# A change to a kernel

A Trainium2 kernel in raw Bass. Each change is traced through the code before it is run; then its result is given, and at the end why.

## The inputs

From the reference program:

~~~python
kernel_name = 'mk_hybrid_d2_jaxref_r8_12bae8'
~~~

The reference program's inputs, by name, type and shape:

~~~text
L0_attn_a_x: float32 [2, 512, 512]
L0_attn_a_w_q: float32 [512, 512]
L0_attn_a_w_k: float32 [512, 512]
L0_attn_a_w_v: float32 [512, 512]
L0_attn_a_w_o: float32 [512, 512]
L0_attn_b_W_in: float32 [2048, 512]
L0_attn_b_conv_w: float32 [1024, 4]
L0_attn_b_conv_b: float32 [1024]
L0_attn_b_W_x: float32 [64, 1024]
L0_attn_b_W_dt: float32 [1024, 32]
L0_attn_b_b_dt: float32 [1024]
L0_attn_b_A_log: float32 [1024, 16]
L0_attn_b_D: float32 [1024]
L0_attn_b_W_out: float32 [512, 1024]
L0_ffn_w_gate: float32 [1376, 512]
L0_ffn_b_gate: float32 [1376]
L0_ffn_w_up: float32 [1376, 512]
L0_ffn_b_up: float32 [1376]
L0_ffn_w_down: float32 [512, 1376]
L0_ffn_b_down: float32 [512]
L1_attn_a_wq: float32 [4096, 512]
L1_attn_a_wk: float32 [1024, 512]
L1_attn_a_wv: float32 [1024, 512]
L1_attn_a_wo: float32 [512, 4096]
L1_attn_b_w_gate: float32 [1376, 512]
L1_attn_b_w_up: float32 [1376, 512]
L1_attn_b_w_down: float32 [512, 1376]
L1_ffn_route_w: float32 [8, 512]
L1_ffn_A: float32 [8, 16, 512]
L1_ffn_Bw: float32 [8, 512, 16]
~~~

## The kernel

This version passes the check below. Parts that the changes do not touch are left out, as marked.

~~~python
from contextlib import ExitStack
import numpy as np
import concourse.bass as bass
from concourse import mybir
F32 = mybir.dt.float32
F32R = mybir.dt.float32r
I32 = mybir.dt.int32
BF16 = mybir.dt.bfloat16
ALU = mybir.AluOpType
ACT = mybir.ActivationFunctionType
AX = mybir.AxisListType
P = 128
B, L, H = 2, 512, 512
TT, HC = L // P, H // P
INTER = 1376
FK = -(-INTER // P)
D_IN, N_ST, R_DT, K_CONV = 1024, 16, 32, 4
DT = D_IN // P
A_HEADS, A_DK = 32, 16
# ... lines 20 to 23 left out
EW = E * R_LORA + E
A_QUADS = A_HEADS // 4
A_ROWS = 3 * A_DK
A_LAG = 6
A_SLOTS = 4
A_VW = 32
# ... lines 30 to 35 left out
HL = L // 2
QS = 8
NG = 4
# ... lines 39 to 45 stand in the diff
    names += [("gv", i) for i in range(2 * HC)] + [("gk", g) for g in range(G_KV)]
    names += [(w, h) for h in range(G_KV * G_REP) for w in ("gq", "go")]
    names += [(w, j, c) for j in range(len(TK_W)) for w in ("tg", "tu") for c in range(HC)]
    names += [("td", k) for k in range(FK)]
    return names
UNIT_AT = {n: i for i, n in enumerate(unit_names())}
def schedule():
    s = []
    def ffn(b):
        s = []
        for k in range(FK + 1):
            s += [("fproj", b, k), ("fmul", b, k)] if k < FK else []
            s += [("fdown", b, k - 1)] if k else []
        return s
    def scan(b):
        return [("scan", b, half, i, q) for half in range(2) for i in range(DT) for q in range(N_ST // QS)]
    def back(b):
        return [("mback", b, i) for i in range(DT + 1)]
    def front(b):
        return [("mproj", b), ("mssm", b), ("mturn", b)]
    def mix(a, c):
        out, done = [], 0
        for n, item in enumerate(a):
            out.append(item)
            want = (n + 1) * len(c) // len(a)
# ... lines 71 to 92 stand in the diff
        return [("fg", item[2]), ("fu", item[2])]
    if kind == "fdown":
        return [("fd", item[2])]
    if kind == "mproj":
        return [("mx", i) for i in range(DT)]
    if kind == "mback":
        i = item[2]
        return ([("mg", i)] if i < DT else []) + ([("mo", i - 1)] if i else [])
    if kind == "gqa":
        out = [("gv", i) for i in range(2 * HC)] + [("gk", 0), ("gq", 0), ("gq", 1)]
# ... lines 103 to 110 left out
    if kind == "topk":
        return [(w, j, c) for j in range(len(TK_W)) for w in ("tg", "tu") for c in range(HC)] + [("td", k) for k in range(FK)]
    return []
def scan_group(b, half, i, g):
    return ((2 * b + half) * DT + i) * (N_ST // NG) + g
def columns(widths):
    at, out = 0, {}
    for name, w in widths:
        out[name] = (at, at + w)
        at += w
    return out, at
# ... lines 122 to 128 stand in the diff
a_scores a_max a_max_split a_max_turned a_max_rows a_max_in_0 a_max_in_1 a_ones_in a_scores_T a_exp a_values a_quad_kept a_quad_turned a_normed o_turned o_hi o_lo a_out
f_gate f_up f_gated f_mul f_split f_acc
m_proj m_pad_zero m_pad m_conv m_silu m_ssm m_ssm_kept m_rms_in m_rms_sqrt m_rows m_turned m_rows_kept m_bc_out m_bc_in_0 m_bc_in_1
m_dt_pre m_dt_exp m_dt_ln m_dt_clip m_dt_sub m_dtx m_dA m_u m_h m_hc m_y m_y_kept
g_v g_v_kept g_k g_q g_swap g_cos g_rot g_roped g_q_high g_k_split g_q_split g_scores g_shift g_exp g_inv g_p g_turned g_pT_act g_pT_dve
# ... lines 134 to 136 left out
""".split()
def added_by_row(items):
    per = dict(attn_out=TT, gqa=TT * G_KV, lora=TT, topk=TT)
    total, done = 0, {}
    for it in items:
# ... lines 142 to 145 left out
        done[it[1]] = total if n else done.get(it[1], 0)
    return done
def hybrid_layers(nc, x_d, units_d, const_d, small_d, bdown_d, out_d):
    items = schedule()
    order = [u for it in items for u in item_units(it)]
    down_units = [u for u, name in enumerate(order) if name[0] in ("fd", "mo", "td")]
    row_done = added_by_row(items)
    first_unit, n = [], 0
    for it in items:
        first_unit.append(n)
        n += len(item_units(it))
    with ExitStack() as ctx:
        def sb(name, shape, dt=F32):
            return ctx.enter_context(nc.sbuf_tensor(name, shape, dt))
# ... lines 160 to 166 stand in the diff
        const = sb("const_sb", [P, CONST_W])
        small = sb("small_sb", [P, SMALL_W])
        bdown = sb("bdown", [P, H])
        ident_r = sb("ident_r", [P, P], F32R)
        mask_r = sb("mask_r", [P, P], F32R)
        ra_hi = sb("ra_hi", [P, HC * EW], F32R)
        ra_lo = sb("ra_lo", [P, HC * EW], F32R)
        negA = sb("negA", [P, DT * N_ST])
        eps = sb("eps", [P, 2])
        x = sb("x_sb", [P, B, TT, H])
        hT_hi = sb("hT_hi", [P, B, HC, L], F32R)
        hT_lo = sb("hT_lo", [P, B, HC, L], F32R)
# ... lines 179 to 183 left out
        sd = sb("sd", [P, TT])
# ... lines 185 to 191 left out
        def cut(stage, words, parts=1, dt=F32):
            at = cuts.get(stage, 0)
# ... lines 194 to 199 left out
        a_v = cut("a", TT * A_HEADS * A_VW, TT)
        a_q, a_k = cut("a", A_SLOTS * 1024, 2 * A_SLOTS, F32R), cut("a", A_SLOTS * 1024, 2 * A_SLOTS, F32R)
        a_hi, a_lo = a_q[:, 2 * A_SLOTS - 2:], a_k[:, 2 * A_SLOTS - 2:]
# ... lines 203 to 207 left out
        a_quad = cut("a", L)
# ... lines 209 to 223 left out
        g_v = cut("g", TT * 1024, TT)
# ... lines 225 to 247 left out
        l_whT = cut("l", L)
        l_eq, l_rank, l_hot = cut("l", TT * E, TT), cut("l", TT * E, TT), cut("l", TT * E, TT)
        l_max, l_first = cut("l", TT), cut("l", TT)
        ps = ctx.enter_context(nc.psum_tensor("ps", [P, 8, 512], F32))
        def col(name, lo=0, hi=None):
            a, b = (CONST if name in CONST else SMALL)[name]
            t = const if name in CONST else small
            return t[:, a + lo:(a + hi if hi is not None else b)]
# ... lines 256 to 262 stand in the diff
            def did(ins, sem=None):
                sem = step if sem is None else sem
                ins.then_inc(sem, 1)
                made[sem.name] = made.get(sem.name, 0) + 1
                eng.wait_ge(sem, made[sem.name])
            def go(ins, sem=None):
                sem = step if sem is None else sem
                ins.then_inc(sem, 1)
                made[sem.name] = made.get(sem.name, 0) + 1
            def own(sem, back):
                if made.get(sem.name, 0) > back:
                    eng.wait_ge(sem, made[sem.name] - back)
            def need(sem, k=1):
                seen[sem.name] = seen.get(sem.name, 0) + k
                eng.wait_ge(sem, seen[sem.name])
            def reuse(name, sem, depth=1, step=1):
                uses[name] = uses.get(name, 0) + 1
                if uses[name] > depth:
                    eng.wait_ge(sem, step * (uses[name] - depth))
# ... lines 282 to 287 left out
            return dict(did=did, go=go, own=own, need=need, reuse=reuse, f_reuse=f_reuse, skip_f=skip_f)
        block = ctx.enter_context(nc.Block())
# ... lines 290 to 296 stand in the diff
                while at["u"] < min(upto, len(order)):
                    u = at["u"]
                    if u >= RING_IN:
                        sp.wait_ge(s["unit_split"], u - RING_IN + 1)
                    sp.dma_start(w_in[:, u % RING_IN], units_d[UNIT_AT[order[u]]]).then_inc(unit_in[u % RING_IN], 16)
                    at["u"] += 1
            def load_bc(b, half, q):
                for r in (q * QS, q * QS + 4, N_ST + q * QS, N_ST + q * QS + 4):
                    sp.dma_start(m_bc[:, r:r + 4], bc_d[b, r:r + 4, half * HL:(half + 1) * HL].partition_broadcast(P))\
                        .then_inc(bc_in[q], 16)
            def load_quad(b, j):
                before = A_QUADS * b + j - A_SLOTS
# ... lines 309 to 345 stand in the diff
                        sp.dma_start(a_k[row:row + 2].bitcast(F32), a_quad[0:2].unsqueeze(1).broadcast_to([2, 2 * A_SLOTS, L]))\
                            .then_inc(s["a_ones_in"], 16)
                    for j in range(A_QUADS):
                        at_q = j % A_SLOTS * 2
                        c["need"](s["a_max_rows"])
                        for h in range(2):
                            row = h * 64 + A_ROWS
                            sp.dma_start(a_q[row:row + 2, at_q:at_q + 2].rearrange("p s t -> p (s t)").bitcast(F32),
                                         a_max_T[16 * h:16 * h + 16, j % 2]).then_inc(max_in[j % 2], 16)
                        if 1 <= j and j + A_SLOTS - 1 < A_QUADS:
                            load_quad(b, j + A_SLOTS - 1)
                elif it[0] == "mturn":
                    c["need"](s["m_rows_kept"])
                    sp.dma_start(bc_d[b], m_ssmT[R_DT:R_DT + 2 * N_ST, :]).then_inc(s["m_bc_out"], 16)
                    sp.wait_ge(s["m_bc_out"], 16 * (b + 1))
                    load_bc(b, 0, 0)
                    load_bc(b, 0, 1)
                elif it[0] == "scan" and it[2:] in ((0, DT - 1, 1), (1, 0, 0)):
                    load_units(first_unit[n] + RING_IN)
                    left = it[4] * QS // NG
                    sp.wait_ge(s["m_u"], (2 * b + 1) * DT * N_ST // NG - left)
                    sp.wait_ge(s["m_hc"], (2 * b + 1) * DT * N_ST // NG - left)
# ... lines 368 to 371 left out
            for b in range(B):
                sp.wait_ge(s["x_added"], row_done[b])
                sp.dma_start(out_d[b].rearrange("(t p) h -> p t h", p=P), x[:, b]).then_inc(s["x_out"], 16)
            sp.wait_ge(s["x_out"], 16 * B)
        @block.gpsimd
        def _(pool):
            c = counting(pool)
            need = c["need"]
            at, ropes = {"u": 0}, {"all": 0, "q": 0}
            pool.wait_ge(s["const_in"], 16)
# ... lines 382 to 388 left out
                    c["did"](nc.gpsimd.tensor_scalar(w_hi[:, r], raw, 1.0, 1.0, ALU.mult, ALU.mult), s["unit_hi"])
                    c["did"](nc.gpsimd.tensor_tensor(w_lo[:, r], raw, w_hi[:, r].bitcast(F32), ALU.subtract), s["unit_split"])
                    at["u"] += 1
            for n, it in enumerate(items):
# ... lines 393 to 396 left out
                        c["did"](nc.gpsimd.tensor_tensor(k_s[:, t], k_u[:, t], k_abs[:, t], ALU.mult), s["k_masked"])
                    split_units(first_unit[n] + len(item_units(it)))
                elif it[0] == "gqa":
                    names = item_units(it)
                    for k, name in enumerate(names):
# ... lines 402 to 406 left out
                        c["did"](nc.gpsimd.tensor_tensor(sw, sw, col("sin"), ALU.mult), s["g_rot"])
                        ropes["all"] += 1
                        if name[0] == "gq":
                            need(s["g_q_high"])
                            r = ropes["q"] % 2
                            c["did"](nc.gpsimd.tensor_tensor(g_q_lo[:, r], g_qk[:, r], g_q_hi[:, r].bitcast(F32), ALU.subtract), s["g_q_split"])
                            ropes["q"] += 1
                    split_units(first_unit[n] + len(names))
                else:
                    split_units(first_unit[n] + len(item_units(it)))
        @block.tensor
        def _(pe):
            c = counting(pe)
# ... lines 420 to 426 stand in the diff
                drains[sem.name] = drains.get(sem.name, 0) + 1
                drained[bank] = (sem, drains[sem.name])
                return ps[:, bank]
            def mm(out, lhsT, rhs, start, stop, sem=None):
                ins = T.matmul(out, lhsT, rhs, start=start, stop=stop)
                if sem is not None:
                    ins.then_inc(sem, 1)
                elif at["owed"]:
                    ins.then_inc(s["unit_used"], at["owed"])
                    at["owed"] = 0
            def mm3(out, lhi, llo, rhi, rlo, start, stop, sem=None):
                mm(out, llo, rhi, start, False)
                mm(out, lhi, rlo, False, False)
                mm(out, lhi, rhi, False, stop, sem)
            def turn(out, in_, sem=None):
                ins = T.transpose(out, in_, ident)
                if sem is not None:
                    ins.then_inc(sem, 1)
            def unit(name, ahead=0):
                u = at["u"] + ahead
                assert order[u] == name, (order[u], name)
                pe.wait_ge(s["unit_split"], u + 1)
                return w_hi[:, u % RING], w_lo[:, u % RING]
# ... lines 450 to 464 stand in the diff
                        k == 0, k == HC - 1, sem if k == HC - 1 else None)
            def turn_tiles(src, turned, drain):
                for k in range(HC):
# ... lines 468 to 483 stand in the diff
                if b == 0:
                    need(s["a_kept_ones"], 2 * TT)
                def maxima(k):
                    j, bank = k // TT - 1, 6 + (k // TT - 1) % 2
                    if k % TT == 0 and 0 <= j < A_QUADS:
                        need(s["a_max_split"])
                        turn(claim(bank, s["a_max_rows"])[0:32, 0:P], a_max_hl[:, j % 2].bitcast(F32), s["a_max_turned"])
                def scores(k, pair):
                    j, r = k // TT, k % TT
# ... lines 493 to 502 stand in the diff
                def scores_T(k, pair):
                    j, r = k // TT, k % TT
                    if not 0 <= k < TT * A_QUADS:
                        return
                    if k == 0 and pair == 0:
                        at["ones"] += 32
                        pe.wait_ge(s["a_ones_in"], at["ones"])
                    if r == 0 and pair == 0:
                        at["maxima"][j % 2] += 32
                        pe.wait_ge(max_in[j % 2], at["maxima"][j % 2])
                    slot = j % A_SLOTS * 2 + pair
# ... lines 514 to 537 left out
            def attn_out(b):
# ... lines 539 to 554 left out
            def fproj(b, k):
                project(claim(4, s["f_gated"]), ("fg", k), b, s["f_gate"])
                project(claim(5, s["f_mul"]), ("fu", k), b, s["f_up"])
            def fdown(b, k):
                down(("fd", k), k, FK - 1, s["f_split"], s["f_acc"])
            def mproj(b):
                for i in range(DT):
# ... lines 562 to 567 stand in the diff
                        mm(ps[:, 6, t * 64:(t + 1) * 64], m_xs[:, i, t * P:(t + 1) * P], col("W_x", i * 64, (i + 1) * 64),
                           i == 0, i == DT - 1, s["m_ssm"] if (t, i) == (TT - 1, DT - 1) else None)
            def mturn(b):
                need(s["m_rows"])
                o = claim(7, s["m_rows_kept"])
# ... lines 573 to 576 left out
            def scan(b, half, i, q):
                def time_steps(i):
                    o = claim(6, s["m_dt_clip"])
                    for r in range(2):
                        mm(o[:, r * HL:(r + 1) * HL], col("W_dt", (i + r) * P, (i + r + 1) * P)[0:R_DT],
                           m_ssmT[0:R_DT, half * HL:(half + 1) * HL], True, True, s["m_dt_pre"] if r else None)
                if (half, i, q) == (0, 0, 0):
                    scan_first(b)
                if (i, q) == (0, 0):
                    time_steps(0)
                if q == 0:
                    if i % 2 and i + 1 < DT:
                        time_steps(i + 1)
                    claim(7, s["m_y_kept"])
                for g in range(q * QS // NG, (q + 1) * QS // NG):
                    need(s["m_hc"])
                    slot = scan_group(b, half, i, g) % G_RING * NG
                    for r in range(NG):
                        st = g * NG + r
                        mm(ps[:, 7, 0:HL], ident, m_st[:, slot + r, 1:SEG], st == 0, st == N_ST - 1, s["m_y"] if r == NG - 1 else None)
            def mback(b, i):
                if i < DT:
                    project(claim(4 + i % 2, s["f_gated"]), ("mg", i), b, s["f_gate"])
                    drains[s["f_mul"].name] += 1
# ... lines 601 to 609 stand in the diff
                    drains["g_swap"] += 1
                    drained[bank] = (s["g_swap"], drains["g_swap"])
                    return o
                project(claim_rope(3), ("gk", 0), b, s["g_k"])
                project(claim_rope(7), ("gq", 0), b, s["g_q"])
                project(claim_rope(7), ("gq", 1), b, s["g_q"])
                need(s["g_v_kept"], 2 * TT)
                def scores(h):
# ... lines 618 to 622 left out
                    for t in range(TT):
                        bank, at_s = g_bank[t]
# ... lines 625 to 678 left out
            def lora(b):
                for t in range(TT):
# ... lines 681 to 686 stand in the diff
                o = claim(6, s["l_kept"])
                for t in range(TT):
                    turn(o[:, t * P:(t + 1) * P], l_wh[:, t], s["l_turned"] if t == TT - 1 else None)
                need(s["l_kept"])
                for t in range(TT):
                    mm(claim(t, s["x_added"]), l_whT[:, t * P:(t + 1) * P], col("Bw"), True, True, s["l_out"])
            def topk(b):
# ... lines 694 to 700 stand in the diff
                    if k < FK:
                        kp = min(P, INTER - k * P)
                        o = claim(4 + k % 2, s["k_lo"])
                        for t in range(TT):
# ... lines 705 to 717 stand in the diff
        def _(act):
            c = counting(act, s["act_step"])
# ... lines 720 to 741 stand in the diff
                        need(s["a_max_turned"])
                        reuse(f"max_in{j % 2}", max_in[j % 2], 1, 2 * 16)
                        go(A(a_max_T[0:32, j % 2], ps[0:32, bank, 0:P], ACT.Copy), s["a_max_rows"])
                for k in range(TT * A_QUADS + A_LAG + 3):
                    kQ = k - A_LAG - 5
                    if kQ >= 0 and kQ % TT == 0:
                        quad = kQ // TT
                        act.wait_ge(s["a_values"], TT * (A_QUADS * b + quad + 1))
                        reuse("a_quad", s["a_quad_turned"])
                        go(A(a_quad, ps[:, 6 + quad % 2], ACT.Copy), s["a_quad_kept"])
# ... lines 752 to 761 left out
            def attn_out(b):
# ... lines 763 to 765 left out
            def fmul(b, k):
# ... lines 767 to 769 left out
            def mproj(b):
# ... lines 771 to 779 left out
            def mssm(b):
                need(s["m_rms_in"])
                did(A(m_rms, m_rms, ACT.Sqrt, bias=eps[:, 1:2]), s["m_rms_sqrt"])
            def mturn(b):
                need(s["m_turned"])
                did(A(m_ssmT[0:64, :], ps[0:64, 7], ACT.Copy), s["m_rows_kept"])
            def scan(b, half, i, q):
                def time_steps(i):
                    need(s["m_dt_pre"])
                    reuse("m_e", s["m_dt_sub"])
                    for r in range(2):
# ... lines 791 to 796 stand in the diff
                    need(s["m_dtx"])
                for g in range(q * QS // NG, (q + 1) * QS // NG):
                    n = scan_group(b, half, i, g)
                    if n >= 2:
                        act.wait_ge(s["m_h"], n - 1)
                    for r in range(NG):
                        st = i * N_ST + g * NG + r
                        go(A(m_dA[:, n % 2 * NG + r, 1:SEG], m_dt[:, i % 4], ACT.Exp, scale=negA[:, st:st + 1]), s["m_dA"])
                if q == 0 and i % 2 and i + 1 < DT:
                    time_steps(i + 1)
# ... lines 807 to 811 left out
            def gqa(b):
# ... lines 813 to 816 left out
                def swap(bank):
# ... lines 818 to 823 left out
                def exp(t):
                    bank, at_s = g_bank[t]
# ... lines 826 to 870 left out
            def lora(b):
                need(s["l_turned"])
                did(A(l_whT, ps[:, 6], ACT.Copy), s["l_kept"])
            def topk(b):
# ... lines 875 to 881 left out
                first = heads_done["counts"]
                def one_bit(counts, cands):
                    act.wait_ge(s["k_cand"], cands + 1)
                    for r in range(2):
                        A(k_sign[:, r * INTER:(r + 1) * INTER], k_abs[:, 2 + r], ACT.Sign, bias=k_cand.bitcast(F32)[:, 2 + r:3 + r], scale=-1.0,
                          accum_out=k_sum[:, r:r + 1]).then_inc(s["k_count"], 1)
                    act.wait_ge(s["k_count"], counts + 2)
                one_bit(first, first // 2)
                with act.Fori(0, 30 // BITS) as r:
                    for j in range(BITS):
                        one_bit(r * (2 * BITS) + (first + 2 + 2 * j), r * BITS + (first // 2 + 1 + j))
                heads_done["counts"] += 62
                for k in range(FK):
                    kp = min(P, INTER - k * P)
# ... lines 896 to 909 stand in the diff
                    stages[it[0]](*it[1:])
        @block.vector
        def _(dve):
# ... lines 913 to 928 stand in the diff
                    go(V.bn_aggr(mv[:, t], stat[:, t]))
                did(V.bn_aggr(mv[:, TT - 1], stat[:, TT - 1]), s["ln_stat"])
                need(s["ln_sqrt"])
# ... lines 932 to 950 stand in the diff
                did(V.reciprocal(a_inv.rearrange("p (t h) -> p t h", t=TT), o[:, :, :, A_DK]))
# ... lines 952 to 958 stand in the diff
                        norm(kN // TT)
                    j, r = k // TT, k % TT
                    if j < A_QUADS:
                        if r == 0:
                            own(s["a_max_split"], 1)
                        for pair in range(2):
                            need(s["a_scores"])
                            top = a_max[:, j % 2].rearrange("p (h c) -> p h c", h=2)[:, :, pair * TT + r]
                            go(V.reduce_max(top, ps[:, pair * 2:pair * 2 + 2], AX.X), s["a_max"])
# ... lines 968 to 974 left out
            def attn_out(b):
# ... lines 976 to 985 left out
            def fmul(b, k):
# ... lines 987 to 994 left out
            def fdown(b, k):
                if k == FK - 1:
                    add_accumulators(b, s["f_acc"])
            def mproj(b):
# ... lines 999 to 1009 left out
            def mssm(b):
# ... lines 1011 to 1023 left out
            def scan(b, half, i, q):
# ... lines 1025 to 1043 left out
                def inputs(half, i, g):
                    n = scan_group(b, half, i, g)
                    slot = n % G_RING * NG
                    if n >= G_RING:
                        dve.wait_ge(s["m_y"], n - G_RING + 1)
                    if i == 0:
                        dve.wait_ge(bc_in[g * NG // QS], 16 * 4 * (2 * b + half + 1))
                    if half:
                        at = i * N_ST + g * NG
# ... lines 1053 to 1055 left out
                def following(g):
                    at = (half * DT + i) * (N_ST // NG) + g + 1
# ... lines 1058 to 1065 left out
                for g in range(q * QS // NG, (q + 1) * QS // NG):
                    n = scan_group(b, half, i, g)
                    slot, dA = n % G_RING * NG, n % 2 * NG
# ... lines 1069 to 1085 left out
                    if half == 0:
                        at = i * N_ST + g * NG
                        did(V.tensor_copy(m_last[:, at:at + NG].unsqueeze(2), m_st[:, slot:slot + NG, HL:SEG]))
                    rows = m_st[:, slot:slot + NG, 1:SEG]
# ... lines 1090 to 1103 left out
            def gqa(b):
                def times_cos(out, bank, sem):
                    need(sem)
# ... lines 1107 to 1109 left out
                    did(V.tensor_tensor(out, part, g_sw[:, done["swap"] % 2], ALU.add), s["g_roped"])
# ... lines 1111 to 1123 left out
                def top(t, src=None):
                    bank, at_s = g_bank[t]
# ... lines 1126 to 1132 left out
                def keep_turned(t):
                    dve.wait_ge(s["g_turned"], done["g"] * TT + t + 1)
                    if done["g"]:
                        dve.wait_ge(s["g_values"], done["g"])
# ... lines 1137 to 1154 left out
                    did(V.tensor_tensor(g_s0, g_s0, col("mask"), ALU.add))
# ... lines 1156 to 1186 left out
            def lora(b):
# ... lines 1188 to 1203 left out
            def topk(b):
# ... lines 1205 to 1216 left out
                cands, steps, counts = done["cands"], done["bits"], 2 * done["cands"]
                def one_bit(j, cands, steps, counts):
                    V.tensor_scalar(k_cand, k_t, k_bit[:, j:j + 1], None, ALU.bitwise_or).then_inc(s["k_cand"], 1)
                    dve.wait_ge(s["k_cand"], cands + 1)
# ... lines 1221 to 1224 left out
                    V.tensor_scalar(k_ok[:, 0:2], k_cnt[:, 0:2], TOPK - 0.5, -1.0, ALU.is_lt, ALU.mult).then_inc(s["k_bits"], 1)
                    dve.wait_ge(s["k_count"], counts + 2)
                    V.tensor_scalar(k_ok[:, 2:4], k_sum, 2.0 * TOPK - INTER - 0.5, -1.0, ALU.is_lt, ALU.mult).then_inc(s["k_bits"], 1)
# ... lines 1228 to 1255 left out
                for t in range(TT):
                    th = thr[:, t:t + 1]
                    did(V.tensor_scalar(k_junk[:, 0], k_abs[:, t], th, None, ALU.is_lt, ALU.add, accum_out=k_cnt[:, t:t + 1]))
                    did(V.tensor_scalar(k_drop[:, t:t + 1], k_cnt[:, t:t + 1], -1.0, TOPK + 0.5, ALU.mult, ALU.add))
                    did(V.tensor_scalar(k_eq, k_abs[:, t], th, None, ALU.is_equal))
                    did(V.tensor_tensor_scan(k_s[:, t], k_eq, k_eq, 0.0, ALU.add, ALU.max))
                    did(V.scalar_tensor_tensor(k_eq, k_s[:, t], k_drop[:, t:t + 1], k_eq, ALU.is_gt, ALU.mult))
                    did(V.scalar_tensor_tensor(k_abs[:, t], k_abs[:, t], th, k_eq, ALU.is_gt, ALU.add), s["k_mask"])
                for k in range(FK):
                    kp = min(P, INTER - k * P)
                    need(s["k_hi"])
# ... lines 1267 to 1288 stand in the diff
    def out_tile(m, rows):
        part = np.zeros((P, H), np.float32)
        part[:rows.shape[0]] = rows
# ... lines 1292 to 1296 left out
    kind, k = name[0], name[1]
    r = slice(k * P, (k + 1) * P)
    if kind in ("aq", "ak", "fg", "fu", "mx", "gq", "gk"):
        src = w[dict(aq="L0_attn_a_w_q", ak="L0_attn_a_w_k", fg="L0_ffn_w_gate", fu="L0_ffn_w_up", mx="L0_attn_b_W_in",
# ... lines 1301 to 1304 left out
    if kind in ("av", "ao", "fd", "mo", "go", "td"):
        src = w[dict(av="L0_attn_a_w_v", ao="L0_attn_a_w_o", fd="L0_ffn_w_down", mo="L0_attn_b_W_out", go="L1_attn_a_wo",
# ... lines 1307 to 1311 left out
    src = w["L1_attn_b_w_gate" if kind == "tg" else "L1_attn_b_w_up"]
# ... lines 1313 to 1344 left out
    put("A_log", by_tile(w["L0_attn_b_A_log"], DT))
# ... lines 1346 to 1348 left out
    put("route_A", by_tile(ra.T, HC))
# ... lines 1350 to 1368 left out
~~~

## The check

Each version is built for the chip and then run in the instruction-level simulator with its race detector on. The run must end, and the outputs must be finite and agree with the reference within bounds. A version can fail by a data race, a semaphore race, a deadlock, NaN or inf, wrong values, a read of memory that it has not written, or a refusal by the build. The simulator fills memory that was never written with NaN and refuses most reads of bytes that still belong to an earlier tile.

## Change 1, to the kernel above

~~~diff
--- before.py
+++ after.py
@@ -39,7 +39,7 @@
 SEG = HL + 1
 G_RING = 3
 def unit_names():
-    names = [("aq", m) for m in range(HC)] + [("ak", m) for m in range(HC)]
+    names = [(w, m) for m in range(HC) for w in ("aq", "ak")]
     names += [("av", c) for c in range(HC)] + [("ao", c) for c in range(HC)]
     names += [(w, k) for k in range(FK) for w in ("fg", "fu", "fd")]
     names += [(w, i) for i in range(DT) for w in ("mx", "mg", "mo")]
@@ -71,22 +71,26 @@
             out += c[done:want]
             done = want
         return out
-    s += [("ln", 0), ("attn_qkv", 0), ("ln", 1), ("attn_heads", 0), ("attn_out", 0)]
-    s += [("attn_qkv", 1), ("ln", 0), ("attn_heads", 1), ("attn_out", 1)]
-    s += ffn(0)[:1] + [("ln", 1)] + ffn(0)[1:]
-    s += ffn(1)[:1] + [("ln", 0)] + ffn(1)[1:2] + front(0) + mix(scan(0), ffn(1)[2:])
-    s += back(0)[:1] + [("ln", 1)] + back(0)[1:]
-    s += front(1) + [("ln", 0)] + mix(scan(1), ffn(0))
-    s += back(1)[:1] + [("ln", 0)] + back(1)[1:]
-    s += [("ln", 1)] + ffn(1) + [("ln", 1)]
+    def ln(b):
+        return [("ln_rows", b), ("ln_turn", b)]
+    s += ln(0) + [("attn_qk", 0), ("ln_rows", 1), ("attn_v", 0), ("ln_turn", 1), ("attn_heads", 0)]
+    s += [("attn_qk", 1), ("attn_out", 0), ("ln_rows", 0), ("attn_v", 1), ("ln_turn", 0), ("attn_heads", 1)]
+    s += ffn(0)[:2] + [("attn_out", 1), ("ln_rows", 1)] + ffn(0)[2:4] + [("ln_turn", 1)] + ffn(0)[4:]
+    s += ffn(1)[:1] + ln(0) + ffn(1)[1:2] + front(0) + mix(scan(0), ffn(1)[2:])
+    s += back(0)[:1] + ln(1) + back(0)[1:]
+    s += front(1) + ln(0) + mix(scan(1), ffn(0))
+    s += back(1)[:1] + ln(0) + back(1)[1:]
+    s += ln(1) + ffn(1) + ln(1)
     s += [("gqa", 0), ("gqa", 1)]
-    both = [("ln", 0), ("ln", 1)], [("lora", 0), ("lora", 1)]
-    s += both[0] + both[1] + both[0] + [("topk", 0), ("topk", 1)] + both[0] + both[1]
+    both, lora = ln(0) + ln(1), [("lora", 0), ("lora", 1)]
+    s += both + lora + both + [("topk", 0), ("topk", 1)] + both + lora
     return s
 def item_units(item):
     kind = item[0]
-    if kind == "attn_qkv":
-        return [("aq", m) for m in range(HC)] + [("ak", m) for m in range(HC)] + [("av", c) for c in range(HC)]
+    if kind == "attn_qk":
+        return [(w, m) for m in range(HC) for w in ("aq", "ak")]
+    if kind == "attn_v":
+        return [("av", c) for c in range(HC)]
     if kind == "attn_out":
         return [("ao", c) for c in range(HC)]
     if kind == "fproj":
@@ -122,7 +126,7 @@
 CONST, CONST_W = columns([("ident", P), ("mask", P), ("key_scale", P), ("cos", L), ("sin", L), ("rev", E)])
 SMALL, SMALL_W = columns([("b_gate", FK), ("b_up", FK), ("conv_w", DT * K_CONV), ("conv_b", DT), ("b_dt", DT), ("D", DT),
                           ("A_log", DT * N_ST), ("W_x", DT * 64), ("W_dt", D_IN), ("route_A", HC * (E * R_LORA + E)), ("Bw", H)])
-SEMS = """const_in small_in bdown_in x_in_0 x_in_1 x_out unit_in_0 unit_in_1 unit_in_2 unit_in_3
+SEMS = """const_in small_in bdown_in x_in_0 x_in_1 x_in_2 x_in_3 x_other x_out unit_in_0 unit_in_1 unit_in_2 unit_in_3
 unit_hi unit_split unit_used consts_ready eps_set negA_exp dve_step act_step x_added
 ln_stat ln_sqrt ln_rows ln_turned ln_hi ln_lo
 a_proj a_hi a_lo a_stack_out_0 a_stack_out_1 a_stack_in_0 a_stack_in_1 a_stack_in_2 a_stack_in_3 a_v a_v_kept a_ones a_kept_ones
@@ -160,7 +164,7 @@
         s = {n: ctx.enter_context(nc.semaphore(n)) for n in SEMS}
         unit_in = [s["unit_in_0"], s["unit_in_1"], s["unit_in_2"], s["unit_in_3"]]
         stack_in = [s["a_stack_in_0"], s["a_stack_in_1"], s["a_stack_in_2"], s["a_stack_in_3"]]
-        x_in = [s["x_in_0"], s["x_in_1"]]
+        x_in = [s["x_in_0"], s["x_in_1"], s["x_in_2"], s["x_in_3"]]
         bc_in = [s["m_bc_in_0"], s["m_bc_in_1"]]
         max_in = [s["a_max_in_0"], s["a_max_in_1"]]
         stack_out = [s["a_stack_out_0"], s["a_stack_out_1"]]
@@ -256,7 +260,7 @@
         def across(ap, n):
             return ap.unsqueeze(ap.ndim).broadcast_to(list(ap.shape) + [n])
         ident = col("ident")
-        stack_d = nc.dram_tensor("stack_scratch", (B, 2, 3, A_HEADS, A_DK, L), F32, kind="Internal").ap()
+        stack_d = nc.dram_tensor("stack_scratch", (B, 2, A_HEADS, 3, A_DK, L), F32, kind="Internal").ap()
         bc_d = nc.dram_tensor("bc_scratch", (B, 2 * N_ST, L), F32, kind="Internal").ap()
         def counting(eng, step=None):
             made, seen, uses = {}, {}, {}
@@ -290,7 +294,8 @@
         @block.sync
         def _(sp):
             c = counting(sp)
-            sp.dma_start(x[:, 0], x_d[0].rearrange("(t p) h -> p t h", p=P)).then_inc(x_in[0], 16)
+            for t in range(TT):
+                sp.dma_start(x[:, 0, t], x_d[0, t * P:(t + 1) * P]).then_inc(x_in[t], 16)
             sp.dma_start(const[:, :], const_d).then_inc(s["const_in"], 16)
             at = {"u": 0, "bc": 0}
             def load_units(upto):
@@ -309,37 +314,38 @@
                 if before >= 0:
                     sp.wait_ge(s["a_scores_T"], 16 * (before + 1))
                 for qk, dst in ((0, a_q), (1, a_k)):
-                    for h in range(4):
-                        row = h % 2 * 64
-                        sp.dma_start(dst[row:row + A_ROWS, j % A_SLOTS * 2 + h // 2].bitcast(F32), stack_d[b, qk, :, 4 * j + h])\
+                    for h in range(2):
+                        row, at_q = h * 64, j % A_SLOTS * 2
+                        sp.dma_start(dst[row:row + A_ROWS, at_q:at_q + 2].bitcast(F32),
+                                     stack_d[b, qk, 4 * j:4 * j + 4].rearrange("(s h) c r t -> h (c r) s t", h=2)[h])\
                             .then_inc(stack_in[j % A_SLOTS], 16)
             load_units(RING_IN)
-            sp.dma_start(x[:, 1], x_d[1].rearrange("(t p) h -> p t h", p=P)).then_inc(x_in[1], 16)
+            sp.dma_start(x[:, 1], x_d[1].rearrange("(t p) h -> p t h", p=P)).then_inc(s["x_other"], 16)
             sp.dma_start(small[:, :], small_d).then_inc(s["small_in"], 16)
             sp.dma_start(bdown[:, :], bdown_d.partition_broadcast(P)).then_inc(s["bdown_in"], 16)
             for n, it in enumerate(items):
                 nxt = first_unit[n] + len(item_units(it))
                 b = it[1]
-                if it[0] == "attn_qkv":
-                    load_units(first_unit[n] + 2 * HC)
-                    for qk in range(2):
-                        for m in range(HC):
-                            if qk:
-                                load_units(first_unit[n] + 2 * HC + m + 1)
+                if it[0] == "attn_qk":
+                    load_units(nxt)
+                    for m in range(HC):
+                        if m == HC - 2:
+                            load_units(nxt + HC)
+                        for qk in range(2):
                             for part, sem, src in ((0, s["a_hi"], a_hi), (1, s["a_lo"], a_lo)):
                                 c["need"](sem)
                                 for slot in (((0, 1), (2,)), ((0, 2), (1,)))[qk][part]:
-                                    sp.dma_start(stack_d[b, qk, slot, 8 * m:8 * m + 8].rearrange("h r t -> (h r) t"), src[:, m % 2].bitcast(F32))\
-                                        .then_inc(stack_out[m % 2], 16)
-                            if qk and m == 1:
-                                sp.wait_ge(stack_out[0], 16 * (3 * HC * b + 9))
-                                load_quad(b, 0)
-                                load_quad(b, 1)
+                                    sp.dma_start(stack_d[b, qk, 8 * m:8 * m + 8, slot].rearrange("h r t -> h r t"), src[:, qk].bitcast(F32))\
+                                        .then_inc(stack_out[qk], 16)
+                        if m == 1:
+                            for r in range(2):
+                                sp.wait_ge(stack_out[r], 16 * 3 * (HC * b + 1))
+                            load_quad(b, 0)
+                            load_quad(b, 1)
                     for r in range(2):
                         sp.wait_ge(stack_out[r], 16 * 3 * HC * (b + 1))
                     load_quad(b, 2)
                     load_quad(b, 3)
-                    load_units(nxt)
                 elif it[0] == "attn_heads":
                     c["need"](s["a_ones"])
                     for row in (A_ROWS, 64 + A_ROWS):
@@ -420,7 +426,7 @@
             need = c["need"]
             T = nc.tensor
             drains, drained = {}, {}
-            at = {"u": 0, "owed": 0, "stacks": [0] * A_SLOTS, "maxima": [0, 0], "ones": 0}
+            at = {"u": 0, "owed": 0, "turned": 0, "stacks": [0] * A_SLOTS, "maxima": [0, 0], "ones": 0}
             def claim(bank, sem):
                 if bank in drained:
                     pe.wait_ge(*drained[bank])
@@ -450,15 +456,23 @@
             def release(k=1):
                 at["u"] += k
                 at["owed"] += k
+            fresh = {b: [] for b in range(B)}
+            def rows_kept(b, k):
+                if fresh[b]:
+                    assert len(fresh[b]) == HC - k
+                    pe.wait_ge(s["ln_lo"], fresh[b].pop(0))
             def project(bank_ap, name, b, sem):
                 hi, lo = unit(name)
                 for k in range(HC):
+                    rows_kept(b, k)
                     w = slice(k * P, (k + 1) * P)
                     mm3(bank_ap, hi[:, w], lo[:, w], hT_hi[:, b, k], hT_lo[:, b, k], k == 0, k == HC - 1,
                         sem if k == HC - 1 else None)
                 release()
-            def rows(bank_ap, names, src_hi, src_lo, t, width, sem):
+            def rows(bank_ap, names, src_hi, src_lo, t, width, sem, b=None):
                 for k in range(HC):
+                    if b is not None:
+                        rows_kept(b, k)
                     hi, lo = unit(names[k], k)
                     w = slice(t * P, (t + 1) * P)
                     mm3(bank_ap[:, 0:width], src_hi[:, k, w], src_lo[:, k, w], hi[:, 0:width], lo[:, 0:width],
@@ -468,16 +482,19 @@
                     o = claim(k, drain)
                     for t in range(TT):
                         turn(o[:, t * P:(t + 1) * P], src[:, t, k * P:(k + 1) * P], turned if t == TT - 1 else None)
-            def ln(b):
+            def ln_turn(b):
                 need(s["ln_rows"], TT)
                 turn_tiles(xn, s["ln_turned"], s["ln_lo"])
-                need(s["ln_lo"], HC)
-            def attn_qkv(b):
-                for w in ("aq", "ak"):
-                    for m in range(HC):
-                        project(claim(4 + m % 2, s["a_lo"]), (w, m), b, s["a_proj"])
-                for t in range(TT):
-                    rows(claim(t, s["a_v_kept"]), [("av", k) for k in range(HC)], hT_hi[:, b], hT_lo[:, b], t, H, s["a_v"])
+                assert not fresh[b]
+                fresh[b] += [HC * at["turned"] + k + 1 for k in range(HC)]
+                at["turned"] += 1
+            def attn_qk(b):
+                for m in range(HC):
+                    for qk, w in enumerate(("aq", "ak")):
+                        project(claim(4 + qk, s["a_lo"]), (w, m), b, s["a_proj"])
+            def attn_v(b):
+                for t in range(TT):
+                    rows(claim(t, s["a_v_kept"]), [("av", k) for k in range(HC)], hT_hi[:, b], hT_lo[:, b], t, H, s["a_v"], b)
                 release(HC)
                 need(s["a_v_kept"], TT)
             def attn_heads(b):
@@ -493,10 +510,13 @@
                     if j >= A_QUADS:
                         return
                     if r == 0 and pair == 0:
-                        at["stacks"][j % A_SLOTS] += 8 * 16
+                        at["stacks"][j % A_SLOTS] += 4 * 16
                         pe.wait_ge(stack_in[j % A_SLOTS], at["stacks"][j % A_SLOTS])
                     slot, bank = j % A_SLOTS * 2 + pair, pair * 2
+                    if k == 0:
+                        pe.wait_ge(*drained[bank + 1])
                     claim(bank, s["a_max"])
+                    drained[bank + 1] = drained[bank]
                     for h in range(2):
                         rows_in = slice(64 * h, 64 * h + A_ROWS)
                         mm(ps[:, bank + h], a_q[rows_in, slot, r * P:(r + 1) * P], a_k[rows_in, slot], True, True, s["a_scores"] if h else None)
@@ -562,6 +582,8 @@
                     project(claim(4 + i % 2, s["m_pad"]), ("mx", i), b, s["m_proj"])
             def mssm(b):
                 need(s["m_silu"], DT)
+                if b == 0:
+                    pe.wait_ge(s["small_in"], 16)
                 claim(6, s["m_ssm_kept"])
                 for t in range(TT):
                     for i in range(DT):
@@ -601,9 +623,11 @@
                 if i:
                     down(("mo", i - 1), i - 1, DT - 1, s["f_split"], s["f_acc"])
             def gqa(b):
+                if b == 0:
+                    pe.wait_ge(s["consts_ready"], 2)
                 for half in range(2):
                     for t in range(TT):
-                        rows(claim(t, s["g_v_kept"]), [("gv", half * HC + k) for k in range(HC)], hT_hi[:, b], hT_lo[:, b], t, 512, s["g_v"])
+                        rows(claim(t, s["g_v_kept"]), [("gv", half * HC + k) for k in range(HC)], hT_hi[:, b], hT_lo[:, b], t, 512, s["g_v"], b)
                     release(HC)
                 def claim_rope(bank):
                     o = claim(bank, s["g_swap"])
@@ -681,6 +705,7 @@
                     o = claim(4 + t // 2, s["l_read"]) if t % 2 == 0 else ps[:, 4 + t // 2]
                     a, w = t % 2 * EW, slice(t * P, (t + 1) * P)
                     for k in range(HC):
+                        rows_kept(b, k)
                         mm3(o[:, a:a + EW], hT_hi[:, b, k, w], hT_lo[:, b, k, w], ra_hi[:, k * EW:(k + 1) * EW],
                             ra_lo[:, k * EW:(k + 1) * EW], k == 0, k == HC - 1, s["l_h"] if k == HC - 1 and t % 2 else None)
                 need(s["l_wh"])
@@ -694,7 +719,7 @@
                 for j, w in enumerate(TK_W):
                     for kind, sem, drain, bank in (("tg", s["k_gate"], s["k_silu"], 0), ("tu", s["k_up"], s["k_up_kept"], 4)):
                         for t in range(TT):
-                            rows(claim(bank + t, drain), [(kind, j, k) for k in range(HC)], hT_hi[:, b], hT_lo[:, b], t, w, sem)
+                            rows(claim(bank + t, drain), [(kind, j, k) for k in range(HC)], hT_hi[:, b], hT_lo[:, b], t, w, sem, b)
                         release(HC)
                 need(s["k_masked"], TT)
                 for k in range(FK + 1):
@@ -705,13 +730,10 @@
                             turn(o[0:kp, t * P:(t + 1) * P], k_s[:, t, k * P:k * P + kp], s["k_turned"] if t == TT - 1 else None)
                     if k:
                         down(("td", k - 1), k - 1, FK - 1, s["k_lo"], s["k_acc"], min(P, INTER - (k - 1) * P))
-            stages = dict(ln=ln, attn_qkv=attn_qkv, attn_heads=attn_heads, attn_out=attn_out, fproj=fproj, fdown=fdown, mproj=mproj, mssm=mssm, mturn=mturn,
+            stages = dict(ln_turn=ln_turn, attn_qk=attn_qk, attn_v=attn_v, attn_heads=attn_heads, attn_out=attn_out, fproj=fproj, fdown=fdown, mproj=mproj, mssm=mssm, mturn=mturn,
                           scan=scan, mback=mback, gqa=gqa, lora=lora, topk=topk)
             pe.wait_ge(s["const_in"], 16)
             for n, it in enumerate(items):
-                if n == 1:
-                    pe.wait_ge(s["small_in"], 16)
-                    pe.wait_ge(s["consts_ready"], 1)
                 if it[0] in stages:
                     stages[it[0]](*it[1:])
         @block.scalar
@@ -720,22 +742,28 @@
             did, go, need, reuse = c["did"], c["go"], c["need"], c["reuse"]
             A = nc.scalar.activation
             heads_done = {"g": 0, "swap": 0, "counts": 0}
-            def ln(b):
+            def ln_rows(b):
                 need(s["ln_stat"])
                 did(A(sd[:, :], mv[:, :, 1], ACT.Sqrt, bias=eps[:, 0:1]), s["ln_sqrt"])
+            def ln_turn(b):
                 for k in range(HC):
                     need(s["ln_turned"])
-                    did(A(hT_hi[:, b, k], ps[:, k], ACT.Copy), s["ln_hi"])
-            def attn_qkv(b):
-                for m in range(2 * HC):
-                    need(s["a_proj"])
-                    reuse(f"a_hi{m % 2}", stack_out[m % 2], 1, 3 * 16)
-                    did(A(a_hi[:, m % 2], ps[:, 4 + m % 2], ACT.Copy), s["a_hi"])
+                    go(A(hT_hi[:, b, k], ps[:, k], ACT.Copy), s["ln_hi"])
+            def attn_qk(b):
+                for m in range(HC):
+                    for qk in range(2):
+                        need(s["a_proj"])
+                        reuse(f"a_hi{qk}", stack_out[qk], 1, 3 * 16)
+                        go(A(a_hi[:, qk], ps[:, 4 + qk], ACT.Copy), s["a_hi"])
+            def attn_v(b):
                 for t in range(TT):
                     need(s["a_v"])
                     did(A(a_v[:, t].rearrange("p (h d) -> p h d", h=A_HEADS)[:, :, 0:A_DK], ps[:, t].rearrange("p (h d) -> p h d", h=A_HEADS), ACT.Copy),
                         s["a_v_kept"])
             def attn_heads(b):
+                if b == 0:
+                    act.wait_ge(s["small_in"], 16)
+                    go(A(negA[:, :], col("A_log"), ACT.Exp), s["negA_exp"])
                 def maxima(k):
                     j, bank = k // TT - 1, 6 + (k // TT - 1) % 2
                     if k % TT == 0 and 0 <= j < A_QUADS:
@@ -791,6 +819,8 @@
                         did(A(m_e[:, r], ps[:, 6, r * HL:(r + 1) * HL], ACT.Abs, bias=col("b_dt", i + r, i + r + 1)))
                     did(A(m_e, m_e, ACT.Exp, scale=-1.0), s["m_dt_exp"])
                     did(A(m_l, m_e, ACT.Ln, bias=1.0), s["m_dt_ln"])
+                if (b, half, i, q) == (0, 0, 0, 0):
+                    act.wait_ge(s["consts_ready"], 2)
                 if (i, q) == (0, 0):
                     time_steps(0)
                 if q == 0 and i % 2 == 0:
@@ -896,14 +926,11 @@
                     need(s["k_turned"])
                     c["f_reuse"]()
                     did(A(f_hi[0:kp, k % 2], ps[0:kp, 4 + k % 2], ACT.Copy), s["k_hi"])
-            stages = dict(ln=ln, attn_qkv=attn_qkv, attn_heads=attn_heads, attn_out=attn_out, fmul=fmul, mproj=mproj, mssm=mssm, mturn=mturn,
+            stages = dict(ln_rows=ln_rows, ln_turn=ln_turn, attn_qk=attn_qk, attn_v=attn_v, attn_heads=attn_heads, attn_out=attn_out, fmul=fmul, mproj=mproj, mssm=mssm, mturn=mturn,
                           scan=scan, mback=mback, gqa=gqa, lora=lora, topk=topk)
             act.wait_ge(s["eps_set"], 2)
+            did(A(sd[:, 0:2], eps[:, :], ACT.Sqrt))
             for n, it in enumerate(items):
-                if n == 1:
-                    act.wait_ge(s["small_in"], 16)
-                    did(A(negA[:, :], col("A_log"), ACT.Exp), s["negA_exp"])
-                    act.wait_ge(s["consts_ready"], 1)
                 if it[0] == "fmul" or it[0] == "mback" and it[2] < DT:
                     c["skip_f"]()
                 if it[0] in stages:
@@ -913,16 +940,22 @@
             c = counting(dve, s["dve_step"])
             did, go, need, reuse = c["did"], c["go"], c["need"], c["reuse"]
             V = nc.vector
-            done = {"g": 0, "bits": 0, "cands": 0, "swap": 0}
+            done = {"g": 0, "rows": 0, "bits": 0, "cands": 0, "swap": 0}
             own, held = c["own"], []
             def split(hi, lo, src, sem):
                 did(V.tensor_copy(hi, src))
                 did(V.tensor_tensor(lo, src, hi.bitcast(F32), ALU.subtract), sem)
             def add_rows(b, t, bank):
                 go(V.tensor_tensor(x[:, b, t], x[:, b, t], ps[:, bank], ALU.add), s["x_added"])
-            def ln(b):
+            def ln_rows(b):
+                first = done["rows"] == 0
+                done["rows"] += 1
+                if done["rows"] == 2:
+                    dve.wait_ge(s["x_other"], 16)
                 own(s["x_added"], 0)
                 for t in range(TT):
+                    if first:
+                        dve.wait_ge(x_in[t], 16)
                     go(V.bn_stats(stat[:, t], x[:, b, t]))
                 own(s["dve_step"], 0)
                 for t in range(TT - 1):
@@ -932,19 +965,30 @@
                 did(V.reciprocal(sd[:, :], sd[:, :]))
                 for t in range(TT):
                     go(V.tensor_scalar(xn[:, t], x[:, b, t], mv[:, t, 0:1], sd[:, t:t + 1], ALU.subtract, ALU.mult), s["ln_rows"])
+            def ln_turn(b):
                 for k in range(HC):
                     need(s["ln_hi"])
                     go(V.tensor_tensor(hT_lo[:, b, k], ps[:, k], hT_hi[:, b, k].bitcast(F32), ALU.subtract), s["ln_lo"])
-            def attn_qkv(b):
+            def attn_qk(b):
+                go(V.memset(a_quad, 1.0), s["a_ones"])
                 if b == 0:
-                    heads = a_v.rearrange("p t (h d) -> p t h d", h=A_HEADS)
-                    for t in range(TT):
-                        go(V.memset(heads[:, t, :, A_DK:A_DK + 1], 1.0), s["a_kept_ones"])
-                        go(V.memset(heads[:, t, :, A_DK + 1:A_VW], 0.0), s["a_kept_ones"])
-                for m in range(2 * HC):
-                    need(s["a_hi"])
-                    reuse(f"a_lo{m % 2}", stack_out[m % 2], 1, 3 * 16)
-                    did(V.tensor_tensor(a_lo[:, m % 2], ps[:, 4 + m % 2], a_hi[:, m % 2].bitcast(F32), ALU.subtract), s["a_lo"])
+                    dve.wait_ge(s["const_in"], 16)
+                    dve.wait_ge(s["small_in"], 16)
+                    dve.wait_ge(s["bdown_in"], 16)
+                for m in range(HC):
+                    if b == 0:
+                        heads = a_v[:, m].rearrange("p (h d) -> p h d", h=A_HEADS)
+                        go(V.memset(heads[:, :, A_DK:A_DK + 1], 1.0), s["a_kept_ones"])
+                        go(V.memset(heads[:, :, A_DK + 1:A_VW], 0.0), s["a_kept_ones"])
+                    for qk in range(2):
+                        need(s["a_hi"])
+                        reuse(f"a_lo{qk}", stack_out[qk], 1, 3 * 16)
+                        go(V.tensor_tensor(a_lo[:, qk], ps[:, 4 + qk], a_hi[:, qk].bitcast(F32), ALU.subtract), s["a_lo"])
+                    if b == 0 and m == 0:
+                        go(V.tensor_copy(ident_r[:, :], ident))
+                        go(V.tensor_copy(mask_r[:, :], col("mask")))
+                    if b == 0 and m == 1:
+                        split(ra_hi[:, :], ra_lo[:, :], col("route_A"), s["consts_ready"])
             def norm(quad):
                 need(s["a_quad_turned"])
                 o = ps[:, 6 + quad % 2].rearrange("p (t h d) -> p t h d", t=TT, h=4)
@@ -952,7 +996,9 @@
                 did(V.tensor_tensor(a_o[:, :, 64 * quad:64 * quad + 64].rearrange("p t (h d) -> p t h d", h=4), o[:, :, :, 0:A_DK],
                                     across(a_inv.rearrange("p (t h) -> p t h", t=TT), A_DK), ALU.mult), s["a_normed"])
             def attn_heads(b):
-                go(V.memset(a_quad, 1.0), s["a_ones"])
+                if b == 0:
+                    dve.wait_ge(s["negA_exp"], 1)
+                    did(V.tensor_scalar(negA[:, :], negA[:, :], -1.0, None, ALU.mult), s["consts_ready"])
                 for k in range(TT * A_QUADS + A_LAG + 3):
                     kN = k - A_LAG - 6
                     if kN >= 0 and kN % TT == 0:
@@ -1267,22 +1313,11 @@
                     c["f_reuse"]()
                     go(V.tensor_tensor(f_lo[0:kp, k % 2], ps[0:kp, 4 + k % 2], f_hi[0:kp, k % 2].bitcast(F32), ALU.subtract), s["k_lo"])
                 add_accumulators(b, s["k_acc"])
-            stages = dict(ln=ln, attn_qkv=attn_qkv, attn_heads=attn_heads, attn_out=attn_out, fmul=fmul, fdown=fdown, mproj=mproj, mssm=mssm,
+            stages = dict(ln_rows=ln_rows, ln_turn=ln_turn, attn_qk=attn_qk, attn_heads=attn_heads, attn_out=attn_out, fmul=fmul, fdown=fdown, mproj=mproj, mssm=mssm,
                           scan=scan, mback=mback, gqa=gqa, lora=lora, topk=topk)
             did(V.memset(eps[:, 0:1], LN_EPS), s["eps_set"])
             did(V.memset(eps[:, 1:2], RMS_EPS), s["eps_set"])
-            dve.wait_ge(x_in[0], 16)
-            for n, it in enumerate(items):
-                if n == 1:
-                    dve.wait_ge(s["const_in"], 16)
-                    dve.wait_ge(s["small_in"], 16)
-                    dve.wait_ge(s["bdown_in"], 16)
-                    dve.wait_ge(x_in[1], 16)
-                    did(V.tensor_copy(ident_r[:, :], ident))
-                    did(V.tensor_copy(mask_r[:, :], col("mask")))
-                    split(ra_hi[:, :], ra_lo[:, :], col("route_A"), None)
-                    dve.wait_ge(s["negA_exp"], 1)
-                    did(V.tensor_scalar(negA[:, :], negA[:, :], -1.0, None, ALU.mult), s["consts_ready"])
+            for it in items:
                 if it[0] in stages:
                     stages[it[0]](*it[1:])
 def unit_block(name, w):
~~~

### Trace

1. Hunks in order.
- `unit_names`: aq and ak interleaved.
- `schedule`: ln becomes `ln_rows` + `ln_turn`, attn_qkv becomes `attn_qk` + `attn_v`; attn_out(0) follows attn_qk(1), attn_out(1) follows ffn(0)[:2].
- SEMS: adds x_in_2, x_in_3, x_other.
- `stack_d`: axes now (qk, head, copy).
- SP: x[:,0] loaded by row tile; two DMAs per qk per quad; stack DMAs keyed on qk.
- PE: `need(ln_lo)` becomes `rows_kept`; the scores' bank+1 is tracked; const waits move.
- ACT: table warm-up into `sd`, `did` becomes `go`, the negA exp moves.
- DVE: per-tile x waits, constants inside attn_qk, a_quad memset earlier.

2. Does the stack write have a legal shape? Destination `stack_d[b, qk, 8 * m:8 * m + 8, slot]` is (8,16,512); source `src[:, qk]` is (128,512). Element counts agree. Unequal shapes already pass in `a_q[...].rearrange("p s t -> p (s t)")`, [2,1024], filled from a [16,128] slice. The source keeps its partition in dim 0, as the Trainium skill (SBUF page) requires.

3. Does the quad read pick the right heads? (4,3,16,512) under `"(s h) c r t -> h (c r) s t"` at [h] gives (48,2,512), with c stride 16·512 and r stride 512, so c and r merge. Head 4j+2s+h lands at row 64h, slot at_q+s; the old head index h' used row 64(h'%2), slot h'//2. The same placement. Two qk times two h is 4 DMAs, 64 counts, matching `+= 4 * 16`.

4. Are stack_out counts unambiguous? Per (m,qk) three DMAs are issued, 48 counts. `reuse(f"a_hi{qk}", stack_out[qk], 1, 3 * 16)` at m=1 waits 48, m=3 waits 144, b=1 m=0 waits 192. The m+1 DMAs cannot be issued before a_hi(m+1), hence after all 48 of m. SP's wait at m=1 is `16 * 3 * (HC * b + 1)`: 48 or 240, exactly the end of m=0 in that batch, already reached when m=1's DMAs went out. Quads 0 and 1 are heads 0..7, all written by m=0. Quads 2 and 3 wait 192(b+1); quad 3 overwrites slots 6,7, which are a_hi/a_lo, only after those DMAs ended.

5. Can SP deadlock in `load_units`? With first unit u0, `load_units(nxt)` ends at u0+7, waiting for unit_split u0+4, so units to u0+3 are split. Without any new SP DMA, PE can project m=0 and m=1: `claim(4 + qk, a_lo)` at m=1 needs only a_lo of m=0, whose reuse wait is absent for b=0 and met for b=1. At m=2, `load_units(nxt + HC)` needs units to u0+7 split; m=0,1 DMAs are out, so a_hi and a_lo of m=2 proceed and PE can issue m=3. No cycle.

6. Removed `need(s["ln_lo"], HC)`: what covers hT? `rows_kept` waits HC·turned+k+1 before each k. Its assert holds: ln_turn(0) is popped by aq0; ln_turn(1) by attn_qk(1); ln_turn(0) by fproj(0,0); ln_turn(1) within ffn(0) by fproj(1,0); later ones by mproj, fproj, gqa, lora, topk. ln(0) after back(1)[:1] stays pending until gqa(0), whose `rows(..., b)` pops it; fresh[0] was emptied by the mixed ffn(0). WAR on hT: ACT waits ln_turned, incremented by a TensorE instruction after the old readers, and matmuls complete in program order (Trainium skill, TensorE page).

7. Which banks relied on that wait? Printed uses of banks 0..3 go through `claim`, except scores' bank+1. At k=0, `pe.wait_ge(*drained[bank + 1])` catches banks 1 and 3 from ln_turn; then `drained[bank + 1] = drained[bank]` carries a_max, whose `reduce_max` reads both banks. In ffn(0), ln_turn(1) takes banks 0..3 before [4:], which begins with fdown(0,0); no accumulator is open.

8. xn, sd and mv are single buffers: can ln_rows run twice before ln_turn? The order strictly alternates everywhere, including `attn_out(1), ln_rows(1)`, fproj/fmul 1, ln_turn(1). DVE's `need(s["ln_hi"])` implies ln_turned, hence PE's `need(s["ln_rows"], TT)`, so sd reads and xn reads have ended.

9. x loads: first ln_rows waits `x_in[t]` before each bn_stats; the second waits x_other. Each semaphore has one DMA.

10. Constants moved. ident_r and mask_r are `go` copies after m=0; are they ordered before heads(0)? The m=1 `split` uses `did`, waiting for every dve_step made so far, and the m=2,3 a_v memsets follow it; PE's `need(s["a_kept_ones"], 2 * TT)` needs all 8. That closes ident_r, mask_r and ra_hi/ra_lo. consts_ready gets one from split and one from negA, so ≥2 is met after both; gqa and ACT's first scan wait for it. ACT waits small_in in heads(0), before fmul; PE waits it in mssm before W_x. PE waits const_in first, and ACT is ordered behind through ln_turned. DVE waits const_in, small_in and bdown_in before using them; SP issues those ahead of its item loop.

11. a_quad memset at attn_qk(1): earlier PE readers ended, since norm(7) on DVE waited a_quad_turned. ACT's next write follows a_values, which follows PE's a_ones_in wait, so the ones DMA has read. negA goes ACT `negA_exp`, DVE in place, ACT. `sd[:, 0:2]` from eps follows eps_set 2 and is a `did`.

12. attn_out(0) now runs beside attn_qk(1) and loaded quads, and fmul(0,0) precedes attn_out(1). Could o_hi/o_lo alias a_q, a_quad or the f buffers? The cuts at 203–207 and 209–223 and attn_out's bodies are left out; no printed line shows an overlap. `mix(scan, ffn)` shows that f buffers already live beside another stage.

13. Semaphores grow by three.

14. No printed line yields a fault. The riskiest new access is the write to bank 1/3 after ln_turn without `need(ln_lo)`, closed by `pe.wait_ge(*drained[bank + 1])`. The residual risk is the overlap of step 12, a possible data race in unseen buffers. The forecast is that the version should pass.

Verdict before the run: it passes the check (chance of passing: 82 in 100).

### Result

The version passed the check. It also gave the right result on a Trainium2 chip.

## Why change 1 passed

A near version failed with a data race:

~~~text
PsumBankConflict: PSUM bank conflict (core 0): PE WRITE(ps) and the earlier Activation READ(ps) both use PSUM bank 1, partitions 0-31, and nothing orders them: the earlier instruction is Activation instruction #21 and engine PE is only synchronized with Activation instructions through #20.
Prior Instruction I-16950 : ACT Activation wait:S[ln_turned]>=6 out=[dt.float32r@hT_hi_set+2560:[[4096, 128], [1, 512]]] in=[dt.float32@ps_set+512:[[4096, 128], [1, 512]], 0, 1, 0] func=ActivationFunctionType.Copy  update:S[ln_hi]++1
[cut]
~~~

From that version to this one:

~~~diff
--- before.py
+++ after.py
@@ -514,5 +514,8 @@
                         pe.wait_ge(stack_in[j % A_SLOTS], at["stacks"][j % A_SLOTS])
                     slot, bank = j % A_SLOTS * 2 + pair, pair * 2
+                    if k == 0:
+                        pe.wait_ge(*drained[bank + 1])
                     claim(bank, s["a_max"])
+                    drained[bank + 1] = drained[bank]
                     for h in range(2):
                         rows_in = slice(64 * h, 64 * h + A_ROWS)
~~~

The weakest place is the start of `attn_heads`. The passing kernel ended each `ln` on PE with `need(s["ln_lo"], HC)`, so banks 0 to 3 were drained before any scores. The change removes that wait, and `ln_turn(1)` now stands directly before `attn_heads(0)`.

`scores` claims only `bank`, yet its two matmuls write `ps[:, bank + h]`, that is banks 0 and 1, or 2 and 3. At k = 0, `claim` on bank 0 waits for `ln_lo` 5. Bank 1's readers finish at `ln_lo` 6, and bank 3's at 8 against 7 for bank 2.

The near version's message shows that gap. The earlier instruction waits `ln_turned>=6`, the second group of four transposes, into bank 1, of the second `ln_turn`. It writes `hT_hi` at offset 2560 = 2048 + 512, which is b = 1, k = 1, and reads `ps` bank 1. PE was synchronized with Activation only through #20; the read is #21.

`pe.wait_ge(*drained[bank + 1])` supplies the missing wait: DVE raises `ln_lo` only after `need(s["ln_hi"])`, so ACT's read has ended too. `drained[bank + 1] = drained[bank]` then hands on `a_max`, whose `reduce_max` reads both banks. The deciding rule, in the message and on the Trainium skill's PSUM page, is that two engines need an order per PSUM bank and quadrant.

The trace in hindsight. The forecast was right, and step 7 decided it: it named banks 1 and 3 as the scores' unclaimed banks, and both lines that close them. The near version's message confirms that risk for bank 1; it does not reach bank 3. Recounted: `stack_out` waits of 48, 144 and 192, SP waits of 48 and 240, 64 counts per quad, eight `a_kept_ones`, three added semaphores.

Step 12 rested on left-out cuts and `attn_out` bodies; the pass shows no race there in this run. Step 5 took the ring depth as 4, whose definition is left out; the run ended, so no deadlock arose.

To carry over. When a blanket drain wait is removed in favour of waits on the data a consumer reads, check every PSUM bank that later matmuls write, including banks written beside the one claimed, against the last readers of that bank on each engine.
